# FiLM-modulated RMS-norm transformer block with softmax attention and GELU MLP

A Trainium2 kernel in raw Bass, and a series of changes to it. Each change is traced through the code, then its result is given.

The kernel runs two batches of 1024 tokens as sixteen 128-token tiles in four groups of four. Each operand of the large products is split into a HI and a LO part, and three matmul passes combine them. A first phase normalises each group and projects it into `hT`, `G_all` and `V_all`. An attention loop over the tiles then takes scores and a softmax, turns the probabilities through the DRAM tensor `crossing`, and accumulates values, while the pool engine splits the MLP weights. The MLP follows group by group; every engine runs its own instruction stream, and all order between engines comes from explicit semaphores, with much memory (`raw`, `probs`, `probsT`, `xn`, `h_full`) reused under several names.

## The inputs

The reference program's inputs, by name, type and shape:

~~~text
x: float32 [2, 1024, 256]
cond_1024: float32 [2, 256]
L0_cond_norm1_w: float32 [256]
L0_cond_film1_w: float32 [256, 512]
L0_cond_film1_b: float32 [512]
L0_cond_q_w: float32 [256, 256]
L0_cond_q_b: float32 [256]
L0_cond_k_w: float32 [256, 256]
L0_cond_k_b: float32 [256]
L0_cond_v_w: float32 [256, 256]
L0_cond_v_b: float32 [256]
L0_cond_proj_w: float32 [256, 256]
L0_cond_proj_b: float32 [256]
L0_cond_norm2_w: float32 [256]
L0_cond_film2_w: float32 [256, 512]
L0_cond_film2_b: float32 [512]
L0_cond_mlp_w1: float32 [256, 1024]
L0_cond_mlp_b1: float32 [1024]
L0_cond_mlp_w2: float32 [1024, 256]
L0_cond_mlp_b2: float32 [256]
~~~

## The kernel

This version passes the check below.

~~~python
from contextlib import ExitStack
import concourse.bass as bass
from concourse import mybir
F32 = mybir.dt.float32
F32R = mybir.dt.float32r
ALU = mybir.AluOpType
ACT = mybir.ActivationFunctionType
AX_X = mybir.AxisListType.X
ds = bass.ds
P = 128
HI, LO = 0, 1
PASSES = [(LO, HI), (HI, LO), (HI, HI)]
EPS = 1e-6
NORM, FB, VB, B1 = (0, 8), (2, 10), 6, 14
NVEC = 22
def film_block_kernel(nc, x, vectors, rows, qk_weights, vp_weights, k_w, film1_wT, film2_wT, out_bias,
                      mlp_w1, mlp_w2, out):
    B, N, D = x.shape
    H = mlp_w1.shape[2]
    DT = D // P
    HT = H // P
    KT = N // P
    TILES = B * KT
    GT = 4
    GW = GT * P
    GROUPS = TILES // GT
    SCALE = float(D) ** -0.5
    LAG = 4
    EARLY = 4
    Q = 32
    QT = P // Q
    VW = D + 2
    assert (B, D, GROUPS, TILES % 2, GW) == (2, 256, 4, 0, 512)
    KW = D + 2
    ctx = ExitStack()
    with ctx:
        def sb(name, shape, dt=F32):
            return ctx.enter_context(nc.sbuf_tensor(name, shape, dt))
        def sem(name):
            return ctx.enter_context(nc.semaphore(name))
        psum = ctx.enter_context(nc.psum_tensor("psum", [P, 8, 512], F32))
        x_rows = sb("x_rows", [P, TILES, D])
        hT = sb("hT", [P, 2, DT, B * N], F32R)
        G_all = sb("G_all", [P, TILES, 2, DT, P], F32R)
        V_all = sb("V_all", [P, TILES, 2, D], F32R)
        w1 = sb("w1", [P, 2, DT, H], F32R)
        w2 = sb("w2", [P, 2, HT, D], F32R)
        raw = sb("raw", [P, DT * (3 * D + KW + 4 * D)])
        probs = sb("probs", [P, 2, N])
        probsT = sb("probsT", [P, 2, 2, KT, P], F32R)
        turned_even = sb("turned", [P, N])
        keys_first = sb("keys_first", [P, 2, QT, KT, Q])
        crossing = nc.dram_tensor("crossing", [TILES, P, N], F32)
        rows_crossing = nc.dram_tensor("rows_crossing", [GROUPS, P, GT * D], F32)
        xn = sb("xn", [P, GT, D])
        h_full = sb("h_full", [P, DT, GW])
        ident = sb("ident", [P, P])
        vcol = sb("vcol", [P, NVEC])
        add_row = sb("add_row", [P, 2, D])
        coef = sb("coef", [P, 2, B, 2 * DT])
        film_sum = sb("film_sum", [P, 2, B, 2 * DT])
        small = sb("small", [P, 8])
        sumsq = sb("sumsq", [P, 2 * TILES])
        meansq = sb("meansq", [P, 2 * TILES])
        rstd = sb("rstd", [P, 2 * TILES])
        power = sb("power", [P, GT])
        key_term = sb("key_term", [P, TILES])
        row_max = sb("row_max", [P, TILES])
        exp_bias = sb("exp_bias", [P, TILES])
        row_sum = sb("row_sum", [P, TILES])
        row_inv = sb("row_inv", [P, TILES])
        at = [0]
        def weight(width):
            part = raw[:, at[0]:at[0] + DT * width]
            at[0] += DT * width
            return part.rearrange("p (t n) -> p t n", t=DT)
        qk_raw, wvT, wp = weight(D + KW), weight(D), weight(D)
        wqT, wkT = qk_raw[:, :, 0:D], qk_raw[:, :, D:]
        QK_END, VP_END = DT * (D + KW), at[0]
        film_wT = [weight(2 * D).rearrange("p t n -> p (t n)").rearrange("p (k d) -> p k d", d=D) for _ in range(2)]
        cond_rows = [keys_first[:, 0, :, :, :].rearrange("p a k n -> p (a k n)")[:, 0:B * D].rearrange(
            "p (r n) -> p r n", n=D), xn[:, 0:B, :]]
        turned = [turned_even[:, :], raw[:, VP_END:VP_END + N]]
        w1_raw, w2_raw = raw[:, 0:DT * H], raw[:, 0:HT * D]
        turned_rows = raw[:, 0:GT * D]
        columns_first = raw[:, GT * D:2 * GT * D].rearrange("p (a d j n) -> p a d j n", a=QT, d=DT, j=GT)
        flat_probs = probs[:, :, :].rearrange("p a n -> p (a n)")
        bv_wide = flat_probs[:, 0:DT * P].rearrange("p (t n) -> p t n", t=DT)
        wk = flat_probs[:, 256:256 + DT * D].rearrange("p (t n) -> p t n", t=DT)
        bias_rows = flat_probs[:, 768:768 + 2 * D].rearrange("p (r n) -> p r n", n=D)
        gelu_full = flat_probs[:, 0:1024].rearrange("p (a n) -> p a n", a=2)
        gelu = G_all[:, :, :, :, :].rearrange("p t a d n -> p (t a d n)").rearrange(
            "p (m a n) -> p m a n", m=HT, a=2)
        flat_probsT = probsT[:, :, :, :, :].rearrange("p a s k n -> p (a s k n)")
        qk_w = flat_probsT[:, 0:2 * DT * D].rearrange("p (a t n) -> p a t n", a=2, t=DT)
        vp_w = flat_probsT[:, 2 * DT * D:2 * DT * (D + VW)].rearrange(
            "p (a t n) -> p a t n", a=2, t=DT)
        w1_flat = w1[:, :, :, :].rearrange("p a t n -> p a (t n)")
        w2_flat = w2[:, :, :, :].rearrange("p a t n -> p a (t n)")
        def bank(i, w=512):
            return psum[:, i, 0:w]
        vec_in, wvp_in, rows_in, w1_in = map(sem, ("vec_in", "wvp_in", "rows_in", "w1_in"))
        w2_in = [sem(f"w2_in{n}") for n in range(4)]
        wqk_in = [sem(f"wqk_in{e}") for e in range(DT)]
        film_in = [sem("film1_in"), sem("film2_in")]
        x_in = [sem(f"x_in{g}") for g in range(GROUPS)]
        x_half_in = sem("x_half_in")
        turned_out = sem("turned_out")
        keys_in = [sem("keys_in_even"), sem("keys_in_odd")]
        stored = sem("stored")
        rows_turned, rows_out, columns_in = sem("rows_turned"), sem("rows_out"), sem("columns_in")
        zeroed, ident_ready, ones_ready = sem("zeroed"), sem("ident_ready"), sem("ones_ready")
        k_in, wide_in, film_sums = sem("k_in"), sem("wide_in"), sem("film_sums")
        shift_ready, coef_ready = sem("shift_ready"), sem("coef_ready")
        qk_done, qk_hi, qk_ready = sem("qk_done"), sem("qk_hi"), sem("qk_ready")
        vp_done, vp_hi, vp_ready = sem("vp_done"), sem("vp_hi"), sem("vp_ready")
        bias_ready = sem("bias_ready")
        wide_ready, addrow_done, addrow_ready = sem("wide_ready"), sem("addrow_done"), sem("addrow_ready")
        mlp_hi, mlp_ready = sem("mlp_hi"), sem("mlp_ready")
        sq_done, mean_done, rstd_done, xn_done = map(sem, ("sq_done", "mean_done", "rstd_done", "xn_done"))
        dve_sq_done = sem("dve_sq_done")
        xT_done, h_done, h_hi, h_ready = sem("xT_done"), sem("h_done"), sem("h_hi"), sem("h_ready")
        G_done, G_hi, G_ready = sem("G_done"), sem("G_hi"), sem("G_ready")
        V_done, V_hi, V_ready = sem("V_done"), sem("V_hi"), sem("V_ready")
        scores_done, max_done, exp_bias_ready = map(sem, ("scores_done", "max_done", "exp_bias_ready"))
        exp_done, blocks_turned, probsT_hi, probsT_ready = map(
            sem, ("exp_done", "blocks_turned", "probsT_hi", "probsT_ready"))
        inv_done, attn_done, residual_ready, rows_done = map(
            sem, ("inv_done", "attn_done", "residual_ready", "rows_done"))
        key_terms, bias2_added, bias_scaled = map(sem, ("key_terms", "bias2_added", "bias_scaled"))
        hidden_done, gelu_done, gelu_ready, mlp_done = map(
            sem, ("hidden_done", "gelu_done", "gelu_ready", "mlp_done"))
        x_v = x.rearrange("b (p t) n -> p b t n", t=KT)
        out_v = out.rearrange("b (p t) n -> p b t n", t=KT)
        block = ctx.enter_context(nc.Block())
        @block.sync
        def _(sp):
            def load(dst, src, done):
                sp.dma_start(dst, src).then_inc(done, 16)
            def load_x(g):
                b, t = divmod(g * GT, KT)
                load(x_rows[:, g * GT:(g + 1) * GT, :], x_v[:, b, t:t + GT, :], x_in[g])
            load(x_rows[:, 0:GT // 2, :], x_v[:, 0, 0:GT // 2, :], x_half_in)
            load(x_rows[:, GT // 2:GT, :], x_v[:, 0, GT // 2:GT, :], x_in[0])
            for e in range(DT):
                load(qk_raw[:, e, :], qk_weights[:, e, :], wqk_in[e])
            load(vcol[:, :], vectors, vec_in)
            load(cond_rows[0], rows[0:B, :].partition_broadcast(P), wide_in)
            load(film_wT[0], film1_wT, film_in[0])
            load(raw[:, QK_END:VP_END], vp_weights, wvp_in)
            load_x(1)
            load(wk, k_w, k_in)
            load(bias_rows[:, :, :], rows[B:B + 2, :].partition_broadcast(P), k_in)
            load(add_row[:, :, :], out_bias.partition_broadcast(P), rows_in)
            load_x(2)
            load_x(3)
            load(film_wT[1], film2_wT, film_in[1])
            sp.wait_ge(addrow_done, 1)
            load(w1_raw.rearrange("p (t n) -> p t n", t=DT), mlp_w1, w1_in)
            sp.wait_ge(coef_ready, B)
            sp.wait_ge(xT_done, GROUPS)
            load(cond_rows[1], rows[0:B, :].partition_broadcast(P), wide_in)
            for t in range(TILES):
                if 9 <= t < 13:
                    sp.wait_ge(mlp_ready, t - 8)
                    load(w2_raw[:, (t - 9) * 512:(t - 8) * 512].rearrange("p (t n) -> p t n", n=D),
                         mlp_w2[:, (t - 9) * 2:(t - 8) * 2, :], w2_in[t - 9])
                sp.wait_ge(turned_out, 16 * (t + 1))
                if t >= 2:
                    sp.wait_ge(probsT_ready, t - 1)
                for q in range(QT):
                    sp.dma_start(
                        keys_first[q * Q:(q + 1) * Q, t % 2, :, :, :].rearrange("p a k n -> p a (k n)"),
                        crossing[t, :, q * KT * Q:(q + 1) * KT * Q].rearrange("(a p) n -> p a n", p=Q),
                    ).then_inc(keys_in[t % 2], 16)
            def cross_rows(g):
                sp.wait_ge(rows_turned, g)
                sp.dma_start(rows_crossing[g, :, :], turned_rows).then_inc(rows_out, 16)
                sp.wait_ge(rows_out, 16 * g)
                sp.wait_ge(h_done, DT * (GROUPS + g))
                for q in range(QT):
                    sp.dma_start(
                        columns_first[q * Q:(q + 1) * Q, :, :, :, :].rearrange("p a d j n -> p a (d j n)"),
                        rows_crossing[g, :, q * GT * DT * Q:(q + 1) * GT * DT * Q].rearrange("(a p) n -> p a n", p=Q),
                    ).then_inc(columns_in, 16)
            def store_rows(g):
                b, first = divmod(g * GT, KT)
                for j in range(0, GT, 2):
                    sp.wait_ge(rows_done, TILES + g * GT + j + 2)
                    sp.dma_start(out_v[:, b, first + j:first + j + 2, :],
                                 x_rows[:, g * GT + j:g * GT + j + 2, :]).then_inc(stored, 16)
            cross_rows(1)
            cross_rows(2)
            store_rows(0)
            cross_rows(3)
            for g in range(1, GROUPS):
                store_rows(g)
            sp.wait_ge(stored, 16 * TILES // 2)
        @block.gpsimd
        def _(pool):
            pool.memset(ident[:, :], 0.0).then_inc(zeroed, 1)
            pool.memset(power[:, :], -0.5).then_inc(ones_ready, 1)
            pool.wait_ge(zeroed, 1)
            pool.affine_select(out=ident[:, :], in_=ident[:, :], compare_op=ALU.not_equal, fill=1.0,
                               base=0, pattern=[[-1, P]], channel_multiplier=1).then_inc(ident_ready, 1)
            pool.wait_ge(ones_ready, 1)
            def inverse_rms(n):
                cols = ds(n * GT, GT)
                pool.wait_ge(sq_done, n + 1)
                if n < GROUPS:
                    pool.wait_ge(dve_sq_done, n + 1)
                pool.tensor_scalar(meansq[:, cols], sumsq[:, cols], 1.0 / D, EPS, ALU.mult, ALU.add
                                   ).then_inc(mean_done, 1)
                pool.wait_ge(mean_done, n + 1)
                pool.tensor_tensor(rstd[:, cols], meansq[:, cols], power[:, :], ALU.pow).then_inc(rstd_done, 1)
            def high_columns(n, g):
                for d in range(DT):
                    pool.wait_ge(h_done, n * DT + d + 1)
                    pool.tensor_scalar(hT[:, HI, d, g * GW:(g + 1) * GW], h_full[:, d, :], 1.0, 0.0, ALU.mult, ALU.add
                                       ).then_inc(h_hi, 1)
            def normed_rows(n, tiles):
                pool.wait_ge(rstd_done, n + 1)
                for j in tiles:
                    t = n * GT + j
                    pool.tensor_scalar(xn[:, j, :], x_rows[:, t, :], rstd[:, t:t + 1], 0.0, ALU.mult, ALU.add
                                       ).then_inc(xn_done, 1)
            inverse_rms(0)
            normed_rows(0, range(GT // 2, GT))
            pool.wait_ge(vec_in, 16)
            pool.wait_ge(ident_ready, 1)
            for d in range(DT):
                pool.tensor_scalar(bv_wide[:, d, :], ident[:, :], 0.0, vcol[:, VB + d:VB + d + 1], ALU.mult, ALU.add
                                   ).then_inc(wide_ready, 1)
            for g in range(1, GROUPS):
                if g > 2:
                    inverse_rms(g)
                high_columns(g - 1, g - 1)
                if g <= 2:
                    inverse_rms(g)
                pool.wait_ge(xT_done, g)
                normed_rows(g, range(GT if g > 1 else GT - 1))
            high_columns(GROUPS - 1, GROUPS - 1)
            def split_weights(src, dst, chunk, first):
                s = slice(chunk * 512, chunk * 512 + 512)
                pool.tensor_scalar(dst[:, HI, s], src[:, s], 1.0, 0.0, ALU.mult, ALU.add).then_inc(mlp_hi, 1)
                pool.wait_ge(mlp_hi, first + chunk + 1)
                pool.tensor_tensor(dst[:, LO, s], src[:, s], dst[:, HI, s].bitcast(F32), ALU.subtract
                                   ).then_inc(mlp_ready, 1)
            def second_bias(t):
                row = x_rows[:, ds(t, 1), :].rearrange("p t n -> p (t n)")
                pool.tensor_tensor(row, row, add_row[:, 1, :], ALU.add).then_inc(bias2_added, 1)
            pool.wait_ge(addrow_ready, 1)
            pool.wait_ge(xn_done, TILES)
            for t in range(TILES):
                pool.wait_ge(probsT_ready, t + 1)
                pool.tensor_tensor(x_rows[:, t, :], x_rows[:, t, :], add_row[:, 0, :], ALU.add
                                   ).then_inc(residual_ready, 1)
                if t == 0:
                    pool.wait_ge(w1_in, 16)
                if 4 <= t < 8:
                    split_weights(w1_raw, w1_flat, t - 4, 0)
                if 10 <= t < 14:
                    pool.wait_ge(w2_in[t - 10], 16)
                    split_weights(w2_raw, w2_flat, t - 10, 4)
                if t == 6:
                    inverse_rms(GROUPS)
                if 10 <= t < 10 + GT:
                    pool.wait_ge(xn_done, TILES + GT)
                    second_bias(t - 10)
                if t == 11:
                    high_columns(GROUPS, 0)
                if t == 13:
                    inverse_rms(GROUPS + 1)
            for g in range(1, GROUPS):
                if g > 1:
                    inverse_rms(g + GROUPS)
                pool.wait_ge(xn_done, TILES + GT * (g + 1))
                for j in range(GT):
                    second_bias(g * GT + j)
                high_columns(g + GROUPS, g)
        @block.scalar
        def _(act):
            def squares(g, tiles=GT):
                act.wait_ge(x_in[g] if g > 0 else x_half_in, 16)
                for j in range(tiles):
                    t = g * GT + j
                    last = act.activation(V_all[:, t, 0, :], x_rows[:, t, :], ACT.Square,
                                          accum_out=sumsq[:, t:t + 1])
                last.then_inc(sq_done, 1)
            def columns(n, which, b, first=0):
                act.wait_ge(xT_done, n + 1)
                for d in range(DT):
                    act.activation(h_full[:, d, :], bank(first + d), ACT.Identity, bias=coef[:, which, b, DT + d],
                                   scale=coef[:, which, b, d]).then_inc(h_done, 1)
            def high_G(g):
                for d in range(DT):
                    act.wait_ge(G_done, DT * g + d + 1)
                    act.activation(G_all[:, g * GT:(g + 1) * GT, HI, d, :],
                                   bank(2 + d).rearrange("p (t n) -> p t n", t=GT), ACT.Identity,
                                   bias=small[:, d:d + 1]).then_inc(G_hi, 1)
            def high_V(g, tiles=range(GT)):
                for j in tiles:
                    act.wait_ge(V_done, GT * g + j + 1)
                    act.copy(V_all[:, g * GT + j, HI, :], bank(4 + j, D)).then_inc(V_hi, 1)
            squares(0, GT // 2)
            for i in range(DT):
                act.wait_ge(qk_done, i + 1)
                act.activation(qk_w[:, HI, i, :], bank(4 + i, D), ACT.Copy, scale=SCALE).then_inc(qk_hi, 1)
                act.activation(vp_w[:, HI, i, D:VW], bank(4 + i)[:, D:VW], ACT.Copy, scale=SCALE).then_inc(qk_hi, 1)
            act.wait_ge(coef_ready, 1)
            columns(0, 0, slice(0, 1))
            squares(1, GT // 2)
            act.wait_ge(vp_done, 1)
            act.copy(vp_w[:, HI, :, 0:D], bank(6).rearrange("p (t n) -> p t n", t=DT)).then_inc(vp_hi, 1)
            squares(2, GT // 2)
            act.wait_ge(bias_scaled, 1)
            high_G(0)
            for g in range(1, GROUPS):
                act.wait_ge(h_ready, DT * g)
                act.wait_ge(coef_ready, g // 2 + 1)
                columns(g, 0, slice(g // 2, g // 2 + 1))
                high_V(g - 1)
                if g == 1:
                    squares(3, GT // 2)
                high_G(g)
            def exp(t):
                parity = t % 2
                act.wait_ge(exp_bias_ready, t + 1)
                if t >= 2:
                    act.wait_ge(blocks_turned, t - 1)
                act.activation(probs[:, parity, :], psum[:, 2 * parity:2 * parity + 2, :].rearrange("p a n -> p (a n)"),
                               ACT.Exp, bias=exp_bias[:, t:t + 1], scale=1.0,
                               accum_out=row_sum[:, t:t + 1]).then_inc(exp_done, 1)
            def crossed_hi(t):
                act.wait_ge(keys_in[t % 2], 16 * QT * (t // 2 + 1))
                if t == 0:
                    act.wait_ge(V_done, TILES)
                if t >= 2:
                    act.wait_ge(attn_done, t - 1)
                act.copy(probsT[:, t % 2, HI, :, :].rearrange("p k (a n) -> p k a n", n=Q),
                         keys_first[:, t % 2, :, :, :].rearrange("p a k n -> p k a n")).then_inc(probsT_hi, 1)
            def store_turned(t):
                act.wait_ge(blocks_turned, t + 1)
                if t >= 1:
                    act.wait_ge(turned_out, 16 * t)
                act.dma_start(crossing[t, :, :], turned[t % 2]).then_inc(turned_out, 16)
            def squares_after(g, tiles=range(GT), place=lambda j: xn[:, j, :]):
                act.wait_ge(rows_done, g * GT + GT)
                if g <= 1:
                    act.wait_ge(xT_done, g + GROUPS)
                else:
                    act.wait_ge(rows_turned, g - 1)
                for j in tiles:
                    last = act.activation(place(j), x_rows[:, ds(g * GT + j, 1), :].rearrange("p t n -> p (t n)"),
                                          ACT.Square, accum_out=sumsq[:, ds(g * GT + (TILES + j), 1)])
                if GT - 1 in tiles:
                    last.then_inc(sq_done, 1)
            def columns_after(g):
                act.wait_ge(h_ready, g * DT + DT * GROUPS)
                if g == 0:
                    columns(GROUPS, 1, slice(0, 1), 4)
                else:
                    act.wait_ge(columns_in, 16 * QT * g)
                    for d in range(DT):
                        act.activation(h_full[:, d, :].rearrange("p (j a n) -> p j a n", j=GT, a=QT),
                                       columns_first[:, :, d, :, :].rearrange("p a j n -> p j a n"), ACT.Identity,
                                       bias=coef[:, 1, g // 2, DT + d:DT + d + 1],
                                       scale=coef[:, 1, g // 2, d:d + 1]).then_inc(h_done, 1)
            squares_place = [h_full[:, 0, D:2 * D], h_full[:, 1, 0:D], h_full[:, 1, D:2 * D], xn[:, GT - 1, :]]
            high_V(GROUPS - 1, range(2))
            for t in range(TILES):
                if t == 1 or t > LAG:
                    store_turned(t - 1)
                if t >= LAG - 1:
                    crossed_hi(t - LAG + 1)
                exp(t)
                if t == 0:
                    high_V(GROUPS - 1, range(2, GT))
                if 2 <= t <= LAG:
                    store_turned(t - 1)
                if t in (8, 9):
                    squares_after(0, (2 * t - 16, 2 * t - 15), lambda j: squares_place[j])
                if t == TILES - 2:
                    columns_after(0)
            def gelu_tile(g, m, before):
                n = g * HT + m
                act.wait_ge(hidden_done, n + 1)
                if before or m >= 2:
                    act.wait_ge(gelu_ready, n - 1)
                elif m == 0:
                    act.wait_ge(blocks_turned, TILES - 1)
                for dst in (gelu_full[:, m % 2, :], gelu[:, m, HI, :]):
                    act.activation(dst, bank(2 + m % 2), ACT.Gelu, bias=vcol[:, B1 + m:B1 + m + 1]
                                   ).then_inc(gelu_done, 1)
            store_turned(TILES - 1)
            squares_after(1)
            crossed_hi(TILES - 3)
            gelu_tile(0, 0, False)
            gelu_tile(0, 1, False)
            crossed_hi(TILES - 2)
            gelu_tile(0, 2, False)
            crossed_hi(TILES - 1)
            gelu_tile(0, 3, False)
            def mlp(g):
                for m in range(0 if g else EARLY, HT):
                    gelu_tile(g, m, g > 0)
                    if m == 5 and g + 1 < GROUPS:
                        columns_after(g + 1)
                    if m == 6 and g + 2 < GROUPS:
                        squares_after(g + 2)
            for g in range(GROUPS):
                mlp(g)
        @block.vector
        def _(dve):
            def film_products(f, b, place, parts=range(2 * DT)):
                for k in parts:
                    dve.tensor_tensor_reduce(place(b * 2 * DT + k), film_wT[f][:, k, :], cond_rows[f][:, b, :], 1.0, 0.0,
                                             ALU.mult, ALU.add, film_sum[:, f, b, k:k + 1]).then_inc(film_sums, 1)
            def coefficients(f, b):
                n = f * B + b + 1
                dve.wait_ge(film_sums, 2 * DT * n)
                if n == 1:
                    dve.wait_ge(vec_in, 16)
                dve.tensor_tensor(coef[:, f, b, :], film_sum[:, f, b, :], vcol[:, FB[f]:FB[f] + 2 * DT], ALU.add
                                  ).then_inc(shift_ready, 1)
                dve.wait_ge(shift_ready, n)
                dve.scalar_tensor_tensor(out=coef[:, f, b, 0:DT], in0=coef[:, f, b, 0:DT], scalar=1.0,
                                         in1=vcol[:, NORM[f]:NORM[f] + DT], op0=ALU.add, op1=ALU.mult
                                         ).then_inc(coef_ready, 1)
            def normed_rows(n, t, tiles=range(GT)):
                dve.wait_ge(rstd_done, n + 1)
                for j in tiles:
                    dve.tensor_scalar(xn[:, j, :], x_rows[:, ds(t + j, 1), :].rearrange("p t n -> p (t n)"),
                                      rstd[:, ds(n * GT + j, 1)], None, ALU.mult).then_inc(xn_done, 1)
            def turn_rows(g):
                dve.wait_ge(xn_done, TILES + GT * (g + 1))
                dve.wait_ge(mlp_ready, 8)
                if g > 1:
                    dve.wait_ge(rows_out, 16 * (g - 1))
                dve.transpose(turned_rows.rearrange("p (q d j n) -> p d j q n", q=QT, d=DT, j=GT),
                              xn[:, :, :].rearrange("p j (d q n) -> p d j q n", d=DT, q=QT)).then_inc(rows_turned, 1)
            def squares(g):
                dve.wait_ge(x_in[g], 16)
                for t in range(g * GT + GT // 2, (g + 1) * GT):
                    last = dve.tensor_tensor_reduce(V_all[:, t, 0, :], x_rows[:, t, :], x_rows[:, t, :], 1.0, 0.0,
                                                    ALU.mult, ALU.add, sumsq[:, t:t + 1])
                last.then_inc(dve_sq_done, 1)
            def low_columns(n, tokens):
                for d in range(DT):
                    dve.wait_ge(h_hi, n * DT + (d + 1))
                    dve.tensor_tensor(hT[:, LO, d, tokens], h_full[:, d, :], hT[:, HI, d, tokens].bitcast(F32),
                                      ALU.subtract).then_inc(h_ready, 1)
            def g_place(part):
                return lambda n: G_all[:, n, part, :, :].rearrange("p t n -> p (t n)")
            squares(0)
            normed_rows(0, 0, range(GT // 2))
            dve.wait_ge(wide_in, 16)
            dve.wait_ge(film_in[0], 16)
            film_products(0, 0, g_place(LO))
            coefficients(0, 0)
            for i in range(DT):
                dve.wait_ge(qk_hi, 2 * i + 2)
                for w, cols in ((qk_w[:, :, i, :], slice(0, D)), (vp_w[:, :, i, D:VW], slice(D, VW))):
                    dve.scalar_tensor_tensor(out=w[:, LO, :], in0=bank(4 + i)[:, cols], scalar=SCALE,
                                             in1=w[:, HI, :].bitcast(F32), op0=ALU.mult, op1=ALU.subtract
                                             ).then_inc(qk_ready, 1)
            squares(1)
            low_columns(0, slice(0, GW))
            dve.wait_ge(k_in, 32)
            bq, bk = bias_rows[:, 0, :], bias_rows[:, 1, :]
            for n, (a, b) in enumerate([(wk[:, j, :], bq) for j in range(DT)] + [(bk, bq)]):
                dve.tensor_tensor_reduce(g_place(HI)(n), a, b, 1.0, 0.0,
                                         ALU.mult, ALU.add, small[:, n:n + 1]).then_inc(bias_ready, 1)
            dve.wait_ge(vp_hi, 1)
            dve.tensor_tensor(vp_w[:, LO, :, 0:D], bank(6).rearrange("p (t n) -> p t n", t=DT),
                              vp_w[:, HI, :, 0:D].bitcast(F32), ALU.subtract).then_inc(vp_ready, 1)
            dve.wait_ge(xT_done, 1)
            normed_rows(1, GT, range(GT - 1, GT))
            dve.wait_ge(addrow_done, 1)
            dve.wait_ge(rows_in, 16)
            dve.tensor_tensor(add_row[:, 0, :], bank(7, D), add_row[:, 0, :], ALU.add).then_inc(addrow_ready, 1)
            dve.wait_ge(bias_ready, DT + 1)
            dve.tensor_scalar(small[:, 0:DT + 1], small[:, 0:DT + 1], SCALE, None, ALU.mult).then_inc(bias_scaled, 1)
            dve.wait_ge(bias_scaled, 1)
            def low_G(g):
                for d in range(DT):
                    dve.wait_ge(G_hi, DT * g + d + 1)
                    dve.scalar_tensor_tensor(out=G_all[:, g * GT:(g + 1) * GT, LO, d, :],
                                             in0=bank(2 + d).rearrange("p (t n) -> p t n", t=GT),
                                             scalar=small[:, d:d + 1],
                                             in1=G_all[:, g * GT:(g + 1) * GT, HI, d, :].bitcast(F32),
                                             op0=ALU.add, op1=ALU.subtract).then_inc(G_ready, 1)
            def low_V(g, tiles=range(GT)):
                for j in tiles:
                    t = g * GT + j
                    dve.wait_ge(V_hi, t + 1)
                    dve.tensor_tensor(V_all[:, t, LO, :], bank(4 + j, D), V_all[:, t, HI, :].bitcast(F32),
                                      ALU.subtract).then_inc(V_ready, 1)
            def group_terms(g):
                dve.tensor_scalar(key_term[:, g * GT:(g + 1) * GT], psum[:, 4:8, D:D + 1].rearrange("p a n -> p (a n)"),
                                  small[:, 2:3], None, ALU.add).then_inc(key_terms, 1)
            def late_place(n):
                return V_all[:, TILES - GT + n % GT, LO, :]
            film_products(0, 1, late_place)
            coefficients(0, 1)
            squares(2)
            low_G(0)
            for g in range(1, GROUPS):
                low_columns(g, slice(g * GW, (g + 1) * GW))
                low_V(g - 1)
                group_terms(g - 1)
                if g == 1:
                    squares(3)
                low_G(g)
            def row_maximum(t):
                col, parity = slice(t, t + 1), t % 2
                dve.wait_ge(scores_done, t + 1)
                dve.reduce_max(row_max[:, col], psum[:, 2 * parity:2 * parity + 2, :].rearrange("p a n -> p (a n)"),
                               AX_X, negate=True).then_inc(max_done, 1)
                dve.wait_ge(max_done, t + 1)
                dve.tensor_scalar(exp_bias[:, col], row_max[:, col], key_term[:, col], key_term[:, col],
                                  ALU.subtract, ALU.add).then_inc(exp_bias_ready, 1)
            def turn_blocks(t):
                dve.wait_ge(exp_done, t + 1)
                if t >= 2:
                    dve.wait_ge(turned_out, 16 * (t - 1))
                dve.transpose(turned[t % 2].rearrange("p (q k n) -> p k q n", q=QT, k=KT),
                              probs[:, t % 2, :].rearrange("p (k q n) -> p k q n", k=KT, q=QT)
                              ).then_inc(blocks_turned, 1)
            def crossed_lo(t):
                dve.wait_ge(probsT_hi, t + 1)
                hi, lo = (probsT[:, t % 2, part, :, :].rearrange("p k (a n) -> p k a n", n=Q) for part in (HI, LO))
                dve.tensor_tensor(lo, keys_first[:, t % 2, :, :, :].rearrange("p a k n -> p k a n"),
                                  hi.bitcast(F32), ALU.subtract).then_inc(probsT_ready, 1)
            def add_attention(t):
                col = slice(t, t + 1)
                dve.wait_ge(attn_done, t + 1)
                dve.reciprocal(row_inv[:, col], row_sum[:, col]).then_inc(inv_done, 1)
                dve.wait_ge(inv_done, t + 1)
                dve.wait_ge(residual_ready, t + 1)
                dve.scalar_tensor_tensor(out=x_rows[:, t, :], in0=bank(6 + t % 2, D), scalar=row_inv[:, col],
                                         in1=x_rows[:, t, :], op0=ALU.mult, op1=ALU.add).then_inc(rows_done, 1)
            for t in range(TILES):
                row_maximum(t)
                if t == 0:
                    low_V(GROUPS - 1, range(2))
                    turn_blocks(0)
                    low_V(GROUPS - 1, range(2, GT))
                    group_terms(GROUPS - 1)
                if t >= LAG - 1:
                    crossed_lo(t - LAG + 1)
                if 2 <= t <= LAG:
                    turn_blocks(t - 1)
                if t >= LAG:
                    add_attention(t - LAG)
                if 5 <= t < 9:
                    if t == 5:
                        dve.wait_ge(film_in[1], 16)
                        dve.wait_ge(wide_in, 32)
                    film_products(1, 0, lambda n: h_full[:, 0, 0:D], (t - 5,))
                    if t == 8:
                        coefficients(1, 0)
                if t in (9, 10):
                    film_products(1, 1, lambda n: xn[:, 2, :] if n % 2 else h_full[:, 0, 0:D], (2 * t - 18, 2 * t - 17))
                    if t == 10:
                        coefficients(1, 1)
                if t in (TILES - 5, TILES - 4):
                    normed_rows(GROUPS, 0, range(2) if t == TILES - 5 else range(2, GT))
                if t == TILES - 1:
                    low_columns(GROUPS, slice(0, GW))
                if t >= LAG:
                    turn_blocks(t)
            crossed_lo(TILES - 3)
            add_attention(TILES - 4)
            def gelu_low(g, m):
                n = g * HT + m
                dve.wait_ge(gelu_done, n * 2 + 2)
                dve.tensor_tensor(gelu[:, m, LO, :], gelu_full[:, m % 2, :], gelu[:, m, HI, :].bitcast(F32),
                                  ALU.subtract).then_inc(gelu_ready, 1)
            gelu_low(0, 0)
            gelu_low(0, 1)
            crossed_lo(TILES - 2)
            add_attention(TILES - 3)
            gelu_low(0, 2)
            normed_rows(GROUPS + 1, GT)
            turn_rows(1)
            crossed_lo(TILES - 1)
            add_attention(TILES - 2)
            gelu_low(0, 3)
            add_attention(TILES - 1)
            def finished_rows(g):
                for j in range(GT):
                    dve.wait_ge(mlp_done, g * GT + (j + 1))
                    dve.wait_ge(bias2_added, g * GT + (j + 1))
                    row = x_rows[:, ds(g * GT + j, 1), :].rearrange("p t n -> p (t n)")
                    dve.tensor_tensor(row, bank(4 + j, D), row, ALU.add).then_inc(rows_done, 1)
            def mlp(g):
                for m in range(0 if g else EARLY, HT):
                    gelu_low(g, m)
                    if m == 0 and g + 1 < GROUPS:
                        normed_rows(g + (GROUPS + 1), g * GT + GT)
                        turn_rows(g + 1)
                    if m == 0:
                        finished_rows(g - 1)
                    if m == 6 and g + 1 < GROUPS:
                        low_columns(g + (GROUPS + 1), slice(g * GW + GW, g * GW + 2 * GW))
            for g in range(GROUPS):
                mlp(g)
            finished_rows(GROUPS - 1)
        @block.tensor
        def _(pe):
            def transpose_rows(n, first=0):
                pe.wait_ge(xn_done, n * GT + GT)
                for d in range(DT):
                    for j in range(GT):
                        last = pe.transpose(bank(first + d)[:, j * P:(j + 1) * P], xn[:, j, d * P:(d + 1) * P], ident[:, :])
                last.then_inc(xT_done, 1)
            def split_matmul(dst, stationary, moving, tiles):
                n = len(tiles) * len(PASSES)
                for a, b in PASSES:
                    for k in tiles:
                        n -= 1
                        last = pe.matmul(dst, stationary(a, k), moving(b, k),
                                         start=(n == len(tiles) * len(PASSES) - 1), stop=(n == 0))
                return last
            def project_g(g):
                if g > 0:
                    pe.wait_ge(G_ready, DT * g)
                s = slice(g * GW, (g + 1) * GW)
                pe.wait_ge(h_hi, DT * (g + 1))
                for j in range(DT):
                    for k in range(DT):
                        pe.matmul(bank(2 + j), qk_w[:, LO, k, j * P:(j + 1) * P], hT[:, HI, k, s],
                                  start=(k == 0), stop=False)
                pe.wait_ge(h_ready, DT * (g + 1))
                for j in range(DT):
                    for part in (LO, HI):
                        for k in range(DT):
                            last = pe.matmul(bank(2 + j), qk_w[:, HI, k, j * P:(j + 1) * P], hT[:, part, k, s],
                                             start=False, stop=(part == HI and k == DT - 1))
                    last.then_inc(G_done, 1)
            def project_v(g):
                for j in range(GT):
                    if g > 0:
                        pe.wait_ge(V_ready, GT * (g - 1) + j + 1)
                        if j == 0:
                            pe.wait_ge(key_terms, g)
                    t = g * GT + j
                    split_matmul(bank(4 + j, VW), lambda a, k: hT[:, a, k, t * P:(t + 1) * P],
                                 lambda b, k: vp_w[:, b, k, :], range(DT)).then_inc(V_done, 1)
            for e in range(DT):
                pe.wait_ge(wqk_in[e], 16)
                for i in range(DT):
                    last = pe.matmul(bank(4 + i, KW), wqT[:, e, i * P:(i + 1) * P], wkT[:, e, :],
                                     start=(e == 0), stop=(e == DT - 1))
                    if e == DT - 1:
                        last.then_inc(qk_done, 1)
            pe.wait_ge(ident_ready, 1)
            transpose_rows(0)
            pe.wait_ge(wvp_in, 16)
            for i in range(DT):
                for e in range(DT):
                    last = pe.matmul(bank(6)[:, i * D:(i + 1) * D], wvT[:, e, i * P:(i + 1) * P], wp[:, e, :],
                                     start=(e == 0), stop=(e == DT - 1))
            last.then_inc(vp_done, 1)
            pe.wait_ge(wide_ready, DT)
            for e in range(DT):
                last = pe.matmul(bank(7, D), bv_wide[:, e, :], wp[:, e, :], start=(e == 0), stop=(e == DT - 1))
            last.then_inc(addrow_done, 1)
            def scores(t):
                if t >= 2:
                    pe.wait_ge(exp_done, t - 1)
                for half in range(2):
                    keys = slice(t // KT * N + half * 512, t // KT * N + half * 512 + 512)
                    last = split_matmul(bank(2 * (t % 2) + half), lambda a, k: G_all[:, t, a, k, :],
                                        lambda s, k: hT[:, s, k, keys], range(DT))
                last.then_inc(scores_done, 1)
            def attention(t):
                pe.wait_ge(probsT_ready, t + 1)
                if t == 0:
                    pe.wait_ge(key_terms, GROUPS)
                    pe.wait_ge(V_ready, TILES)
                if t >= 2:
                    pe.wait_ge(rows_done, t - 1)
                n = 0
                for k in range(KT):
                    for a, s in PASSES:
                        last = pe.matmul(bank(6 + t % 2, D), probsT[:, t % 2, a, k, :], V_all[:, t // KT * KT + k, s, :],
                                         start=(n == 0), stop=(n == KT * len(PASSES) - 1))
                        n += 1
                last.then_inc(attn_done, 1)
            pe.wait_ge(qk_ready, 2 * DT)
            for g in range(GROUPS):
                project_g(g)
                if g + 1 < GROUPS:
                    pe.wait_ge(h_done, DT * (g + 1))
                    transpose_rows(g + 1)
                else:
                    pe.wait_ge(h_done, DT * GROUPS)
                    scores(0)
                if g == 0:
                    pe.wait_ge(vp_ready, 1)
                    pe.wait_ge(addrow_ready, 1)
                project_v(g)
            pe.wait_ge(G_ready, DT * GROUPS)
            scores(1)
            for t in range(2, TILES):
                scores(t)
                if t >= LAG:
                    attention(t - LAG)
                if t == TILES - 3:
                    transpose_rows(GROUPS, 4)
            def hidden(g, m, before=True):
                n = g * HT + m
                if before:
                    pe.wait_ge(gelu_done, n * 2 - 2)
                split_matmul(bank(2 + m % 2), lambda a, k: w1[:, a, k, m * P:(m + 1) * P],
                             lambda b, k: hT[:, b, k, ds(g * GW, GW)], range(DT)).then_inc(hidden_done, 1)
            def project_hidden(g, m, before=True):
                pe.wait_ge(gelu_ready, g * HT + (m + 1))
                for j in range(GT):
                    if m == 0 and (before or j >= 2):
                        pe.wait_ge(rows_done, g * GT + (TILES - GT + j + 1))
                    for n, (a, b) in enumerate(PASSES):
                        last = pe.matmul(bank(4 + j, D), gelu[:, m, a, j * P:(j + 1) * P], w2[:, b, m, :],
                                         start=(m == 0 and n == 0), stop=(m == HT - 1 and n == len(PASSES) - 1))
                    if m == HT - 1:
                        last.then_inc(mlp_done, 1)
            def mlp(g, before):
                for m in range(HT):
                    if before or m >= EARLY:
                        if m == 0:
                            pe.wait_ge(h_ready, g * DT + DT * (GROUPS + 1))
                        hidden(g, m)
                    if m >= 2:
                        project_hidden(g, m - 2, before)
                    elif before:
                        project_hidden(g - 1, HT - 2 + m)
            attention(TILES - 4)
            pe.wait_ge(mlp_ready, 4)
            pe.wait_ge(h_ready, DT * (GROUPS + 1))
            pe.wait_ge(exp_done, TILES)
            hidden(0, 0, False)
            hidden(0, 1, False)
            attention(TILES - 3)
            hidden(0, 2)
            hidden(0, 3)
            attention(TILES - 2)
            attention(TILES - 1)
            pe.wait_ge(mlp_ready, 8)
            for g in range(GROUPS):
                mlp(g, g > 0)
            for m in (HT - 2, HT - 1):
                project_hidden(GROUPS - 1, m)
def laid_out(x, cond_1024, **w):
    import numpy as np
    w = {k.removeprefix("L0_cond_"): np.asarray(v) for k, v in w.items()}
    def by_partition(a):
        return np.ascontiguousarray(a.reshape(-1, P, a.shape[1]).transpose(1, 0, 2))
    def side_by_side(*arrays):
        return np.ascontiguousarray(np.concatenate([by_partition(a).reshape(P, -1) for a in arrays], axis=1))
    wk_bk = np.concatenate([w["k_w"].T, w["k_b"].reshape(-1, 1), w["k_b"].reshape(-1, 1)], axis=1)
    vectors = [w[n] for n in ("norm1_w", "film1_b", "v_b", "norm2_w", "film2_b", "mlp_b1")]
    vectors = np.concatenate([v.reshape(-1, P) for v in vectors], axis=0)
    return {
        "x": np.ascontiguousarray(x),
        "vectors": np.ascontiguousarray(vectors.T),
        "rows": np.concatenate([np.asarray(cond_1024), w["q_b"][None], w["k_b"][None]], axis=0),
        "qk_weights": by_partition(np.concatenate([w["q_w"].T, wk_bk], axis=1)),
        "vp_weights": side_by_side(w["v_w"].T, w["proj_w"]),
        "k_w": by_partition(w["k_w"]),
        "film1_wT": by_partition(w["film1_w"].T),
        "film2_wT": by_partition(w["film2_w"].T),
        "out_bias": np.stack([w["proj_b"], w["mlp_b2"]]),
        "mlp_w1": by_partition(w["mlp_w1"]),
        "mlp_w2": by_partition(w["mlp_w2"]),
    }
def kernel(**inputs):
    import concourse.bacc as _bacc
    from concourse import mybir as _mybir
    from concourse.bass_utils import run_bass_kernel_spmd as _run
    nc = _bacc.Bacc("TRN2", target_bir_lowering=False, num_devices=1)
    arrays, args = {}, []
    for name, a in laid_out(**inputs).items():
        arrays[f"in_{name}_dram"] = a
        args.append(nc.dram_tensor(f"in_{name}_dram", a.shape, _mybir.dt.from_np(a.dtype), kind="ExternalInput").ap())
    shape = arrays["in_x_dram"].shape
    args.append(nc.dram_tensor("out_0_dram", shape, _mybir.dt.float32, kind="ExternalOutput").ap())
    film_block_kernel(nc, *args)
    r = _run(nc, [arrays], core_ids=[0])
    return r.results[0]["out_0_dram"]
~~~

## The check

Each version is built for the chip and then run in the instruction-level simulator with its race detector on. The run must end, and the outputs must be finite and agree with the reference within bounds. A version can fail by a data race (a PSUM bank conflict among them), a semaphore race, a deadlock, NaN or inf, wrong values, a read of memory that it has not written, or a refusal by the build. The simulator fills memory that was never written with NaN and refuses most reads of bytes that still belong to an earlier tile.

## Change 1, to the kernel above

~~~diff
--- before.py
+++ after.py
@@ -737,7 +737,7 @@
                     elif before:
                         project_hidden(g - 1, HT - 2 + m)
             attention(TILES - 4)
-            pe.wait_ge(mlp_ready, 4)
+            pe.wait_ge(mlp_ready, 8)
             pe.wait_ge(h_ready, DT * (GROUPS + 1))
             pe.wait_ge(exp_done, TILES)
             hidden(0, 0, False)
@@ -747,7 +747,6 @@
             hidden(0, 3)
             attention(TILES - 2)
             attention(TILES - 1)
-            pe.wait_ge(mlp_ready, 8)
             for g in range(GROUPS):
                 mlp(g, g > 0)
             for m in (HT - 2, HT - 1):
~~~

The tensor engine now waits for `mlp_ready` at 8 before `hidden(0, 0, False)`, in place of a wait for 4 there and for 8 after `attention(TILES - 1)`. Two things are to be checked: whether `mlp_ready` can reach 8 without any work that the tensor engine issues after that wait, and whether the single wait orders every read of `w1` and `w2` after `split_weights`.

`mlp_ready` reaches 8 in pool tile 13, with `w2` chunk 3. That tile needs `probsT_ready` at 14, from `crossed_lo(TILES - 3)`, hence `crossed_hi(13)`, hence `attn_done` at 12. `attention(11)` gives it, issued in the score loop at t = 15, before the moved wait. Chunk 3 is loaded in sync tile 12, behind a wait for `mlp_ready` at no more than 4. Pool tile 11 needs `h_done` from `columns_after(0)`, which rests on `transpose_rows(GROUPS, 4)` at t = 13. On the vector engine `crossed_lo(TILES - 3)` precedes `gelu_low(0, 0)`; on the scalar engine `crossed_hi(TILES - 3)` precedes `gelu_tile(0, 0, False)`. Nothing in the chain needs `hidden`, so 8 can be reached.

Counts 1 to 4 come from the `w1` chunks and 5 to 8 from `w2`. Each increment sits on the LO subtract, which has waited for its HI write through `mlp_hi`. Four chunks of 512 cover all 2048 columns of each weight. `hidden(0, 0, False)`, the first reader of `w1`, and every `project_hidden`, the readers of `w2`, stand behind the wait on the same queue, so both weights are complete when read.

Verdict: it passes the check.

Result: the version passed the check.

## Change 2, on top of change 1

~~~diff
--- before.py
+++ after.py
@@ -561,7 +561,7 @@
                     if t == 8:
                         coefficients(1, 0)
                 if t in (9, 10):
-                    film_products(1, 1, lambda n: xn[:, 2, :] if n % 2 else h_full[:, 0, 0:D], (2 * t - 18, 2 * t - 17))
+                    film_products(1, 1, lambda n: h_full[:, 0, 0:D], (2 * t - 18, 2 * t - 17))
                     if t == 10:
                         coefficients(1, 1)
                 if t in (TILES - 5, TILES - 4):
~~~

The change sends all the elementwise outputs of `film_products(1, 1, ...)` to `h_full[:, 0, 0:D]`, where they previously alternated with `xn[:, 2, :]`. Two things are to be checked: whether the two products of one iteration are ordered in their writes to that scratch, and whether `h_full[:, 0, 0:D]` is free of accesses by `squares_after` and the other engines at that time.

At t = 9 the call passes parts `(2 * t - 18, 2 * t - 17)`, that is 0 and 1, and `film_products` issues two `tensor_tensor_reduce` instructions with no wait between them. Both now write `h_full[:, 0, 0:D]`. The last wait on the vector engine's own work before them is `dve.wait_ge(inv_done, t + 1)` in `add_attention(5)`, which covers instructions up to the reciprocal. After it come the `scalar_tensor_tensor` into `x_rows`, product 0 and product 1. No semaphore tells the second product that the first has finished, so the two writes of `h_full` are unordered and the race detector stops at this first pair.

`squares_place` uses `h_full[:, 0, D:2 * D]`, both halves of `h_full[:, 1, :]` and `xn[:, GT - 1, :]`, all outside the scratch. `columns_after(0)` writes `h_full` only after `xT_done` at 5, which rests on `normed_rows` in iterations 11 and 12. That place holds.

A chip would lose nothing: no instruction uses the scratch values, and the sums go to separate columns of `film_sum`. Only the detector's ordering rule is broken.

Verdict: it fails with a data race.

Result: the version failed with a data race.

~~~text
RaceCondition: Single-core race (core 0)
WRITE(h_full) without proper synchronization with prior op WRITE(h_full) which is DVE instruction #147, but this WRITE is only synchronized with DVE instructions through #145.
Prior Instruction I-1045 : DVE TENSOR_TENSOR_REDUCE out=[dt.float32@h_full_set:[[1024, 128], [1, 256]], dt.float32@film_sum_set+12:[[16, 128], [1, 1]]] in=[dt.float32@raw_set+3076:[[4100, 128], [1, 256]], dt.float32@xn_set+256:[[1024, 128], [1, 256]], 0, 1] isa_opcode=174 verify=True op_name=TENSOR_TENSOR_REDUCE rd1_en=True subdim=0 shape=CustomDveShape.TTSS imm2=0.0 row=1 perf_max=0 stateful=False 
[cut]
~~~

## Change 3, to the kernel above

~~~diff
--- before.py
+++ after.py
@@ -639,8 +639,8 @@
                             last = pe.matmul(bank(2 + j), qk_w[:, HI, k, j * P:(j + 1) * P], hT[:, part, k, s],
                                              start=False, stop=(part == HI and k == DT - 1))
                     last.then_inc(G_done, 1)
-            def project_v(g):
-                for j in range(GT):
+            def project_v(g, tiles=range(GT)):
+                for j in tiles:
                     if g > 0:
                         pe.wait_ge(V_ready, GT * (g - 1) + j + 1)
                         if j == 0:
@@ -701,10 +701,14 @@
                 if g == 0:
                     pe.wait_ge(vp_ready, 1)
                     pe.wait_ge(addrow_ready, 1)
-                project_v(g)
+                if g + 1 < GROUPS:
+                    project_v(g)
             pe.wait_ge(G_ready, DT * GROUPS)
             scores(1)
-            for t in range(2, TILES):
+            project_v(GROUPS - 1, range(2))
+            scores(2)
+            project_v(GROUPS - 1, range(2, GT))
+            for t in range(3, TILES):
                 scores(t)
                 if t >= LAG:
                     attention(t - LAG)
~~~

The change splits the last group's `project_v` into two pairs of tiles, issued after `scores(1)` and after `scores(2)`. Two things are to be checked: whether the wait of `scores(2)` on `exp_done` forms no cycle with the waits on `V_done` and `V_hi`, and whether `vp_w`, which shares memory with `probsT`, stays intact until the last `project_v` has read it.

`scores(2)` waits for `exp_done` at 1. The scalar engine runs `high_V(GROUPS - 1, range(2))` before `exp(0)`, and that needs `V_done` at 13 and 14, given by `project_v(GROUPS - 1, range(2))`, issued ahead of `scores(2)`. `exp(0)` also needs `row_maximum(0)`, fed by `scores(0)`. The second `high_V`, after `exp(0)`, needs `V_done` at 15 and 16, given after `scores(2)`, which asks nothing of it. The vector engine reaches `row_maximum(1)` after `V_hi` at 16, so `exp_done` reaches 2 and `scores(3)` proceeds. No circle closes.

`vp_w` holds columns 1024 to 2055 of `flat_probsT`. `probsT` parity 0 has HI in 0 to 1023 and LO in 1024 to 2047; parity 1 starts at 2048. The first write, `crossed_hi(0)`, waits for `V_done` at `TILES` = 16. The Trainium skill, "TensorE: Matmul & The Clock Gate", states that matmuls complete in program order, so 16 means every reader of `vp_w` has ended. `crossed_lo(0)` follows through `probsT_hi`, and `crossed_hi(1)` stands behind the same wait on the scalar queue, so `vp_w` stays intact.

Verdict: it passes the check.

Result: the version passed the check.
